# Transformer block with banded attention, head-softmax attention and routed experts

A Trainium2 kernel in raw Bass, and a series of changes to it. Each change is traced through the code, then its result is given.

The kernel normalises and transposes tokens held in SBUF, adds a banded attention and an attention whose softmax runs over the heads, routes tokens to experts after each of the two attentions, and stores the result. In `banded_attention`, each of 4 batches is cut into 11 query tiles of 100, with two head halves per tile. The tensor engine forms scores in PSUM, the vector engine takes the negated maximum, the scalar engine takes exponentials into `prob`, and the tensor engine transposes `prob` into `turned`, which the vector engine copies to `probT` for the product with the values. Finished tiles are divided into `on`, transposed into `outT` and copied to `attT`. In that stage a hand-over is a semaphore count that starts at `ONE` plus credits and is raised by the producing instruction.

## The inputs

The reference program's inputs, by name, type and shape:

~~~text
L0_attn_a_hidden_states: float32 [4, 1024, 128]
L0_attn_a_Wq: float32 [128, 128]
L0_attn_a_bq: float32 [128]
L0_attn_a_Wk: float32 [128, 128]
L0_attn_a_bk: float32 [128]
L0_attn_a_Wv: float32 [128, 128]
L0_attn_a_bv: float32 [128]
L0_attn_a_Wo: float32 [128, 128]
L0_attn_a_bo: float32 [128]
L0_attn_b_Wq: float32 [128, 128]
L0_attn_b_bq: float32 [128]
L0_attn_b_Wk: float32 [128, 128]
L0_attn_b_bk: float32 [128]
L0_attn_b_Wv: float32 [128, 128]
L0_attn_b_bv: float32 [128]
L0_attn_b_Wo: float32 [128, 128]
L0_attn_b_bo: float32 [128]
L0_ffn_gate_w: float32 [32, 128]
L0_ffn_gate_bias: float32 [32]
L0_ffn_expert_gate: float32 [32, 64, 128]
L0_ffn_expert_up: float32 [32, 64, 128]
L0_ffn_expert_down: float32 [32, 128, 64]
L0_ffn_shared_gate: float32 [128, 128]
L0_ffn_shared_up: float32 [128, 128]
L0_ffn_shared_down: float32 [128, 128]
~~~

## The kernel

This version passes the check below. Parts that the changes do not touch are left out, as marked.

~~~python
from contextlib import ExitStack
import numpy as np
import concourse.bass as bass
from concourse import mybir
F32 = mybir.dt.float32
F16 = mybir.dt.float16
BF16 = mybir.dt.bfloat16
ALU = mybir.AluOpType
ACT = mybir.ActivationFunctionType
AX = mybir.AxisListType
P = 128
B, S, E = 4, 1024, 128
T = B * S
NT = T // P
BT = S // P
NH, D = 16, 8
NG, GH = 4, 4
BLK = 512
NBLK = T // BLK
TB = BLK // P
SCALE = float(D) ** -0.5
EPS = 1e-5
CHUNK, LEFT = 10, 25
QT = 100
KW = QT + LEFT
NQT = -(-S // QT)
QPAD = NQT * QT
KPAD = QPAD + LEFT
HH = NH // 2
VA = D + 1
QS = 64
VSLOT = 32
NEXP, INTER = 32, 64
NPAIR = NEXP // 2
EGRP, EPG = 4, 8
TOPG = 2
ROUTED = 2.5
BIG = 1e30
WSCALE = 16.0
ASCALE = 4.0
NU = NPAIR + 1
ONE = 1
def tile_at(t, i):
    return t[:, bass.ds(i, 1), :].rearrange("p a e -> p (a e)")
# ... lines 45 to 51 left out
class Mem:
# ... lines 53 to 58 left out
    def sb(self, name, shape, dt=F32):
        return self.ctx.enter_context(self.nc.sbuf_tensor(f"{self.stage}_{name}", shape, dt))
    def ps(self, name, shape, dt=F32):
        return self.ctx.enter_context(self.nc.psum_tensor(f"{self.stage}_{name}", shape, dt))
    def sem(self, name, by=None, credits=0):
        s = self.ctx.enter_context(self.nc.semaphore(f"{self.stage}_{name}"))
        if by:
            self.sems.append((s, by, credits))
        return s
    def start(self, eng, name):
        for s, by, credits in self.sems:
            if by == name:
                eng.sem_inc(s, ONE + credits)
def product(pe, out, w, i, hi, lo, start=True, stop=True):
    pe.matmul(out, w[:, i, 0, :], hi, start=start, stop=False)
    pe.matmul(out, w[:, i, 0, :], lo, start=False, stop=False)
# ... lines 75 to 86 left out
        def _(sp):
            for dst, src in loads:
                sp.dma_start(dst, src).then_inc(weights_loaded, 16)
            for dst, src in pairs[1::2]:
                sp.dma_start(dst, src).then_inc(loaded, 16)
            sp.wait_ge(loaded, 16 * len(pairs))
        @block.scalar
        def _(act):
            act.dma_start(x[:, :, :], x_dram.rearrange("b (t p) e -> p (b t) e", p=P)).then_inc(x_loaded, 16)
            for dst, src in pairs[0::2]:
                act.dma_start(dst, src).then_inc(loaded, 16)
            act.wait_ge(weights_loaded, 16 * len(loads))
            for t in (bias_full, bias_high):
                last = act.activation(t[:, :, :, :], bias[:, :, :, :], ACT.Copy, scale=ASCALE)
            last.then_inc(high_ready, 1)
            for n, (parts, scale, _) in enumerate(weights):
                act.activation(parts[:, :, 0, :], whole[:, n, 0:parts.shape[1], :], ACT.Copy, scale=scale).then_inc(high_ready, 1)
        @block.vector
        def _(dve):
            dve.wait_ge(weights_loaded, 16 * len(loads))
            dve.wait_ge(loaded, 16 * len(pairs))
            dve.wait_ge(high_ready, 1)
            dve.scalar_tensor_tensor(c["bias_parts"][:, :, :, :], bias_high[:, :, :, :], c["bias_rows"][:, 0:1], bias_full[:, :, :, :],
                                     ALU.mult, ALU.add).then_inc(low_ready, 1)
            for n, (parts, scale, _) in enumerate(weights):
                dve.wait_ge(high_ready, n + 2)
                dve.scalar_tensor_tensor(parts[:, :, 1, :], whole[:, n, 0:parts.shape[1], :], scale, parts[:, :, 0, :],
                                         ALU.mult, ALU.subtract).then_inc(low_ready, 1)
            dve.wait_ge(x_loaded, 16)
def layernorm_transposed(nc, stage, c, x, xnT, pad=0, scores=None):
    with Mem(nc, stage) as m:
# ... lines 118 to 131 left out
        def _(dve):
            m.start(dve, "dve")
            L = Chain(dve, chain).link
            for t in range(NT):
                last = dve.bn_stats(stats[:, t, :], x[:, t, :])
            L(last)
            for t in range(NT):
                last = dve.bn_aggr(mv[:, t, :], stats[:, t, :])
            L(last)
            dve.tensor_scalar(std[:, :], mv[:, :, 1], EPS, None, ALU.add).then_inc(var_ready, 1)
            dve.wait_ge(std_ready, ONE + 1)
            L(dve.reciprocal(rstd[:, :], std[:, :]))
            def normalise(k, u):
                dve.wait_ge(turned_ready, ONE + k)
                for j in range(TB):
                    t = k * TB + j
                    last = dve.tensor_scalar(xn[:, u, j, :], tile_at(x, t), tile_at(mv, t)[:, 0:1], rstd[:, bass.ds(t, 1)], ALU.subtract, ALU.mult)
                last.then_inc(xn_ready, 1)
            def low_part(k, u):
                dve.wait_ge(high_ready, ONE + k + 1)
                at = bass.ds(k * BLK + pad, BLK)
                dve.tensor_tensor(xnT[:, 1, at], turned[:, u, :], xnT[:, 0, at],
                                  ALU.subtract).then_inc(low_ready, 1)
            def pair_of(k, last):
                for u in range(2):
                    if not (last and u == 1):
                        normalise(k + (u + 1), (u + 1) % 2)
                    low_part(k + u, u)
            normalise(0, 0)
            with dve.Fori(0, NBLK // 2 - 1) as pair:
                pair_of(pair * 2, False)
            pair_of(NBLK - 2, True)
        @block.tensor
        def _(pe):
            m.start(pe, "pe")
            def logits_of(k, u):
                pe.wait_ge(xs_ready, ONE + k + 2)
                pe.wait_ge(logits_read, ONE + k)
                for j in range(TB):
                    last = pe.matmul(logits[:, u, j * NEXP:(j + 1) * NEXP], xs[:, u, j * P:(j + 1) * P],
                                     c["gate_w"][:, :], start=(j == 0), stop=True, skip_group_check=True)
                last.then_inc(logits_ready, 1)
            def pair_of(k, first):
                for u in range(2):
                    pe.wait_ge(xn_ready, ONE + k + u + 1)
                    pe.wait_ge(low_ready, ONE + k + u)
                    for j in range(TB):
                        last = pe.transpose(turned[:, u, j * P:(j + 1) * P], xn[:, u, j, :], c["ident"][:, :])
                    last.then_inc(turned_ready, 1)
                    if scores is not None and not (first and u == 0):
                        logits_of(k + (u - 1), 1 - u)
            pair_of(0, True)
            with pe.Fori(1, NBLK // 2) as pair:
                pair_of(pair * 2, False)
            if scores is not None:
                logits_of(NBLK - 1, 1)
        @block.scalar
        def _(act):
            m.start(act, "act")
            act.wait_ge(var_ready, ONE + 1)
            act.activation(std[:, :], std[:, :], ACT.Sqrt).then_inc(std_ready, 1)
            if scores is not None:
                act.preload_act_table_set("sigmoid_and_others")
            def score_of(k, u):
                act.wait_ge(logits_ready, ONE + k + 1)
                act.activation(scores[:, bass.ds(k * TB, TB), :], logits[:, u, 0:TB * NEXP].rearrange("p (t e) -> p t e", t=TB),
                               ACT.Sigmoid).then_inc(logits_read, 1)
            def pair_of(k, first):
                for u in range(2):
                    act.wait_ge(turned_ready, ONE + k + u + 2)
                    if scores is not None:
                        act.activation(xs[:, u, :], turned[:, u, :], ACT.Copy).then_inc(xs_ready, 1)
                    act.activation(xnT[:, 0, bass.ds(k * BLK + (u * BLK + pad), BLK)], turned[:, u, :], ACT.Copy).then_inc(high_ready, 1)
                    if scores is not None and not (first and u == 0):
                        score_of(k + (u - 1), 1 - u)
            pair_of(0, True)
            with act.Fori(1, NBLK // 2) as pair:
                pair_of(pair * 2, False)
            if scores is not None:
                score_of(NBLK - 1, 1)
class Projections:
    UNITS = 2 * NG * (S // BLK)
    QUNITS = UNITS // 2
    RING = 4
    ON_ACT = 2
# ... lines 217 to 227 left out
    def unit(self, u):
        g, h = divmod(u // 2, S // BLK)
        return u % 2, g, h
    def clear_pads(self, pool, sem):
        n = 0
        for t, lo, hi in ((self.xnT, 0, self.pad), (self.xnT, self.pad + T, self.xnT.shape[2]), (self.HB, 0, self.hpad),
                          (self.HB, self.hpad + S, self.HB.shape[2]), (self.GR, 0, self.gpad), (self.GR, self.gpad + S, self.GR.shape[2])):
            if hi > lo:
                pool.memset(t[:, :, lo:hi], 0.0).then_inc(sem, 1)
                n += 1
        return n
    def on_pe(self, pe, b):
        for u in range(self.UNITS):
            kind, g, h = self.unit(u)
            at = bass.ds(b * S + (self.pad + h * BLK), BLK)
            bank = self.banks[u % self.RING]
            if u >= self.RING:
                pe.wait_ge(self.parts_done, ONE + b * self.UNITS + u - self.RING + 1)
            weight = (kind ^ self.by_head) * NG + g
            product(pe, bank, self.c[self.att + "parts"], weight, self.xnT[:, 0, at], self.xnT[:, 1, at], stop=False)
            pe.matmul(bank, self.c["bias_parts"][:, "ab".index(self.att[0]), weight, :], self.c["ones2"][:, :],
                      start=False, stop=True).then_inc(self.proj_ready, 1)
    def values_on_pe(self, pe, b, starts, rows, ready):
        w = self.c[self.att + "parts"]
        for i, start in enumerate(starts):
            bank, j = self.banks[i // TB], i % TB
            if j == 0:
                pe.wait_ge(self.parts_done, ONE + (b + 1) * self.UNITS - self.RING + i // TB + 1)
            at = bass.ds(b * S + start, rows)
            out = bank[0:rows, j * P:(j + 1) * P]
            pe.matmul(out, self.xnT[:, 0, at], w[:, 2 * NG, 0, :], start=(j == 0), stop=False, skip_group_check=True)
            pe.matmul(out, self.xnT[:, 0, at], w[:, 2 * NG, 1, :], start=False, stop=False, skip_group_check=True)
            last = pe.matmul(out, self.xnT[:, 1, at], w[:, 2 * NG, 0, :], start=False, stop=True, skip_group_check=True)
            if j == TB - 1 or i == len(starts) - 1:
                last.then_inc(ready, 1)
# ... lines 263 to 282 left out
                dve.wait_ge(self.heads_done, ONE + b * self.QUNITS + u // 2)
                buf = u // 2 % 2
                ch = Chain(dve, self.parts_ready, b * self.QUNITS + u // 2)
                ch.link(dve.scalar_tensor_tensor(self.parts[:, buf, :], high, self.low_rows[self.by_head][:, 0:1], whole, ALU.mult, ALU.add))
                for n4 in range(self.ON_ACT, GH):
                    last = dve.tensor_scalar(self.HB[:, GH * g + n4, self.hpad + h * BLK:self.hpad + (h + 1) * BLK], self.parts[:, buf, :],
                                             self.c["head_rows"][:, n4:n4 + 1], None, ALU.mult)
            else:
                last = dve.scalar_tensor_tensor(self.GR[:, g, self.gpad + h * BLK:self.gpad + (h + 1) * BLK],
                                                high, self.low_rows[1 - self.by_head][:, 0:1], whole, ALU.mult, ALU.add)
            last.then_inc(self.parts_done, 1)
def project_out(pe, c, att, out, attT, n):
    for j in range(TB):
        o = out[:, j * P:(j + 1) * P]
        pe.matmul(o, attT[:, (n * TB + j) * P:(n * TB + j + 1) * P], c[att + "WoT"][:, :], start=(j == 0), stop=False, skip_group_check=True)
        last = pe.matmul(o, c["ones"][0:1, :], c[att + "bo"][0:1, :], start=False, stop=True, skip_group_check=True)
    return last
def banded_attention(nc, c, x, xnT):
    NSTEP = 2 * NQT
    FRONT = NSTEP + 1
    NVG = -(-NQT // TB)
    with Mem(nc, "band") as m:
        score = m.ps("score", [P, 2, 2, BLK])
        turned = m.ps("turned", [P, 2, BLK])
        outp = m.ps("outp", [P, BLK])
        outT = m.ps("outT", [P, BLK])
        pr = Projections(m, c, "a_", xnT, "k", (LEFT, LEFT, 0), KPAD + QT, QPAD + QT, [score[:, u // 2, u % 2, :] for u in range(4)])
        vw = m.sb("vw", [P, NQT * NH, VA])
        shift = m.sb("shift", [P, 2, HH], BF16)
        prob = m.sb("prob", [P, 2, HH, KW])
        probT = m.sb("probT", [P, 2, HH, QT])
        rden = m.sb("rden", [P, NH])
        on = m.sb("on", [P, NH, D])
        attT = m.sb("attT", [P, QPAD])
        cleared, v_ready, v_done = m.sem("cleared", "pool"), m.sem("v_ready", "pe"), m.sem("v_done", "dve")
        score_ready, shift_ready, shifted = m.sem("score_ready", "pe"), m.sem("shift_ready", "dve"), m.sem("shifted", "pe")
        prob_ready, turned_ready = m.sem("prob_ready", "act"), m.sem("turned_ready", "pe", 1)
        probT_ready, half_done = m.sem("probT_ready", "dve"), m.sem("half_done", "pe", 1)
        on_ready, onT_ready, attT_ready = m.sem("on_ready", "dve"), m.sem("onT_ready", "pe"), m.sem("attT_ready", "act")
        proj_ready, added, chain, passed = m.sem("proj_o_ready", "pe"), m.sem("added", "dve"), m.sem("chain", "dve"), m.sem("pe_passed")
        block = m.ctx.enter_context(nc.Block())
        NCLEAR = 6
        @block.gpsimd
        def _(pool):
            m.start(pool, "pool")
            n = pr.clear_pads(pool, cleared)
            pool.memset(vw[:, :, D:VA], 1.0).then_inc(cleared, 1)
            assert n + 1 == NCLEAR
        @block.tensor
        def _(pe):
            m.start(pe, "pe")
            pe.wait_ge(cleared, ONE + NCLEAR)
            def scores_of(t, h):
                for k in range(2):
                    g = 2 * h + k
                    pe.matmul(score[0:QT, h, k, 0:GH * KW].rearrange("p (a w) -> p a w", a=GH), pr.GR[:, g, bass.ds(t * QT, QT)],
                              pr.HB[:, g * GH:(g + 1) * GH, bass.ds(t * QT, KW)], start=True, stop=False, skip_group_check=True)
                for k in range(2):
                    last = pe.matmul(score[0:QT, h, k, 0:GH * KW].rearrange("p (a w) -> p a w", a=GH), c["identb"][0:QT, 0:QT],
                                     tile_at(c["band"], t)[0:QT, :][:, None, :].broadcast_to([QT, GH, KW]),
                                     start=False, stop=False, skip_group_check=True)
                last.then_inc(score_ready, 1)
            def take_maximum(b, t, h):
                pe.wait_ge(shift_ready, ONE + b * FRONT + t * 2 + (h + 1))
                for k in range(2):
                    last = pe.matmul(score[0:QT, h, k, 0:GH * KW].rearrange("p (a w) -> p a w", a=GH), c["identb"][0:QT, 0:QT],
                                     shift[0:QT, h, k * GH:(k + 1) * GH][:, :, None].broadcast_to([QT, GH, KW]),
                                     start=False, stop=True, skip_group_check=True)
                last.then_inc(shifted, 1)
            def turn(step, h):
                pe.wait_ge(prob_ready, ONE + step + 1)
                pe.wait_ge(probT_ready, ONE + step)
                for j in range(HH):
                    last = pe.transpose(turned[0:KW, j // GH, (j % GH) * QT:(j % GH + 1) * QT],
                                        prob[0:QT, h, j, :], c["ident"][0:QT, 0:QT])
                last.then_inc(turned_ready, 1)
            def attend(step, tile, t, h):
                pe.wait_ge(probT_ready, ONE + step + 1)
                if h == 0:
                    pe.wait_ge(on_ready, ONE + tile)
                for j in range(HH):
                    n = HH * h + j
                    last = pe.matmul(outp[0:QT, n * VA:(n + 1) * VA], probT[0:KW, h, j, :], tile_at(vw, t * NH + n)[0:KW, :],
                                     start=(n == 0), stop=True, skip_group_check=True)
                last.then_inc(half_done, 1)
            def turn_output(tile):
                pe.wait_ge(on_ready, ONE + tile + 1)
                pe.wait_ge(attT_ready, ONE + tile)
                pe.transpose(outT[:, 0:QT], on[0:QT, :, :].rearrange("p n d -> p (n d)"),
                             c["ident"][0:QT, 0:QT]).then_inc(onT_ready, 1)
            def tile_of(b, t, first):
                step, tile = b * NSTEP + t * 2, b * NQT + t
                pe.wait_ge(prob_ready, ONE + step)
                scores_of(t, 1)
                take_maximum(b, t, 0)
                if not first:
                    turn(step - 1, 1)
                    attend(step - 2, tile - 1, t - 1, 0)
                pe.wait_ge(prob_ready, ONE + step + 1)
                scores_of(t + 1, 0)
                take_maximum(b, t, 1)
                turn(step, 0)
                if not first:
                    attend(step - 1, tile - 1, t - 1, 1)
                    turn_output(tile - 1)
            with pe.Fori(0, B) as b:
                pe.wait_ge(shift_ready, ONE + b * FRONT)
                pr.on_pe(pe, b)
                pr.values_on_pe(pe, b, [w * QT for w in range(NQT)], KW, v_ready)
                pe.wait_ge(pr.parts_done, ONE + (b + 1) * pr.UNITS)
                pe.wait_ge(pr.heads_done, ONE + (b + 1) * pr.QUNITS + 2)
                pe.wait_ge(v_done, ONE + (b + 1) * NVG)
                pe.wait_ge(added, ONE + b * 2)
                scores_of(0, 0)
                tile_of(b, 0, True)
                with pe.Fori(1, NQT) as t:
                    tile_of(b, t, False)
                end, last_tile = (b + 1) * NSTEP, (b + 1) * NQT - 1
                turn(end - 1, 1)
                attend(end - 2, last_tile, NQT - 1, 0)
                attend(end - 1, last_tile, NQT - 1, 1)
                turn_output(last_tile)
                pe.wait_ge(attT_ready, ONE + (b + 1) * NQT)
                for n, o in enumerate((outp, outT)):
                    project_out(pe, c, "a_", o, attT, n).then_inc(proj_ready, 1)
        @block.scalar
        def _(act):
            m.start(act, "act")
            def exponentials(step, h):
                act.wait_ge(shifted, ONE + step + 1)
                act.wait_ge(turned_ready, ONE + step)
                act.activation(prob[0:QT, h, :, :].rearrange("p (k a) w -> p k (a w)", k=2),
                               score[0:QT, h, :, 0:GH * KW], ACT.Exp, scale=SCALE / ASCALE ** 2).then_inc(prob_ready, 1)
            def copy_output(tile, t):
                act.wait_ge(onT_ready, ONE + tile + 1)
                act.activation(attT[:, bass.ds(t * QT, QT)], outT[:, 0:QT], ACT.Copy).then_inc(attT_ready, 1)
            with act.Fori(0, B) as b:
                pr.on_act(act, b)
                for h in range(2):
                    exponentials(b * NSTEP + h, h)
                act.wait_ge(proj_ready, ONE + b * 2)
                with act.Fori(1, NQT) as t:
                    for h in range(2):
                        exponentials(b * NSTEP + t * 2 + h, h)
                    copy_output(b * NQT + t - 1, t - 1)
                copy_output((b + 1) * NQT - 1, NQT - 1)
        @block.vector
        def _(dve):
            m.start(dve, "dve")
            def largest(b, front, h):
                dve.wait_ge(score_ready, ONE + front + 1)
                dve.wait_ge(shift_ready, ONE + front)
                dve.tensor_reduce(shift[0:QT, h, :].rearrange("p (k a) -> p k a", k=2),
                                  score[0:QT, h, :, 0:GH * KW].rearrange("p k (a w) -> p k a w", a=GH),
                                  AX.X, ALU.max, negate=True).then_inc(shift_ready, 1)
            def copy_turned(step, h):
                dve.wait_ge(turned_ready, ONE + step + 2)
                dve.wait_ge(half_done, ONE + step)
                dve.tensor_copy(probT[0:KW, h, :, :].rearrange("p (k a) q -> p k (a q)", k=2),
                                turned[0:KW, :, 0:GH * QT]).then_inc(probT_ready, 1)
            def divide(tile):
                dve.wait_ge(half_done, ONE + 2 * tile + 3)
                dve.wait_ge(on_ready, ONE + tile)
                o = outp[0:QT, 0:NH * VA].rearrange("p (n v) -> p n v", v=VA)
                ch = Chain(dve, chain, tile)
                ch.link(dve.reciprocal(rden[0:QT, :], o[:, :, D]))
                dve.wait_ge(onT_ready, ONE + tile)
                dve.tensor_tensor(on[0:QT, :, :], o[:, :, 0:D], rden[0:QT, :][:, :, None].broadcast_to([QT, NH, D]),
                                  ALU.mult).then_inc(on_ready, 1)
            def tile_of(b, t, first):
                step, tile, front = b * NSTEP + t * 2, b * NQT + t, b * FRONT + t * 2
                largest(b, front + 1, 1)
                if not first:
                    copy_turned(step - 1, 1)
                largest(b, front + 2, 0)
                copy_turned(step, 0)
                if not first:
                    divide(tile - 1)
            with dve.Fori(0, B) as b:
                dve.wait_ge(onT_ready, ONE + b * NQT)
                pr.on_dve(dve, b)
                for g in range(NVG):
                    n = min(TB, NQT - g * TB)
                    dve.wait_ge(v_ready, ONE + b * NVG + g + 1)
                    for j in range(n):
# ... lines 468 to 472 left out
                largest(b, b * FRONT, 0)
                tile_of(b, 0, True)
                with dve.Fori(1, NQT) as t:
                    tile_of(b, t, False)
                copy_turned((b + 1) * NSTEP - 1, 1)
                divide((b + 1) * NQT - 1)
                for n, o in enumerate((outp, outT)):
                    dve.wait_ge(proj_ready, ONE + b * 2 + n + 1)
                    xt = x[:, bass.ds(b * BT + n * TB, TB), :]
                    dve.tensor_tensor(xt, xt, o[:, :].rearrange("p (t e) -> p t e", t=TB), ALU.add).then_inc(added, 1)
def head_softmax_attention(nc, c, x, xnT):
    NQ = S // P
    UB = NQ * BT
    FRONT = 2 * UB + 1
    NVG = BT // TB
    LAG, RING = 2, 4
    ON_DVE = 14
    with Mem(nc, "head") as m:
# ... lines 491 to 500 left out
        lnd = m.sb("lnd", [P, P])
        outT = m.sb("outT", [P, S])
        cleared, v_ready, v_done = m.sem("cleared", "pool"), m.sem("v_ready", "pe"), m.sem("v_done", "dve")
        score_ready, shift_ready, shifted = m.sem("score_ready", "pe"), m.sem("shift_ready", "dve"), m.sem("shifted", "pe")
        ex_ready, den_ready = m.sem("ex_ready", "act"), m.sem("den_ready", "pe", 1)
        quarter_ready, rest_ready = m.sem("quarter_ready", "pool"), m.sem("rest_ready", "pool", 1)
        recip_ready, prob_ready = m.sem("recip_ready", "act", 1), m.sem("prob_ready", "dve", 1)
        av_done, outT_ready = m.sem("av_done", "pe", RING - 1), m.sem("outT_ready", "act")
        proj_ready, added = m.sem("proj_o_ready", "pe"), m.sem("added", "dve")
        vs_cleared = m.sem("vs_cleared", "dve")
        act_chain, pool_chain = m.sem("act_chain", "act"), m.sem("pool_chain", "pool")
        block = m.ctx.enter_context(nc.Block())
        NCLEAR = 1
        @block.gpsimd
        def _(pool):
            m.start(pool, "pool")
            n = pr.clear_pads(pool, cleared)
            assert n == NCLEAR
            def sum_heads(unit, kt):
                e, hf = ex[:, kt % RING, :, :], half[:, kt % 2, :, :]
                ch = Chain(pool, pool_chain, unit)
                pool.wait_ge(ex_ready, ONE + 2 * unit + 2)
                pool.wait_ge(den_ready, ONE + unit)
                ch.link(pool.tensor_tensor(hf, e[:, 0:8, :], e[:, 8:16, :], ALU.add))
                pool.tensor_tensor(hf[:, 0:4, :], hf[:, 0:4, :], hf[:, 4:8, :], ALU.add).then_inc(quarter_ready, 1)
            def weigh_rest(unit, kt):
                pool.wait_ge(recip_ready, ONE + unit + 2)
                e = ex[:, kt % RING, ON_DVE:, :]
                pool.tensor_tensor(e, e, recip[:, kt % 2, :][:, None, :].broadcast_to([P, NH - ON_DVE, P]),
                                   ALU.mult).then_inc(rest_ready, 1)
            def chunk_of(b, q, first):
                for kt in range(BT):
                    unit = b * UB + q * BT + kt
                    sum_heads(unit, kt)
                    if not (first and kt < LAG):
                        weigh_rest(unit - LAG, (kt - LAG) % BT)
            with pool.Fori(0, B) as b:
                chunk_of(b, 0, True)
                with pool.Fori(1, NQ) as q:
                    chunk_of(b, q, False)
                for kt in range(BT - LAG, BT):
                    weigh_rest(b * UB + (UB - BT + kt), kt)
        @block.tensor
        def _(pe):
            m.start(pe, "pe")
            pe.wait_ge(cleared, ONE + NCLEAR)
            def scores_of(q, s):
                kt, h = divmod(s % (2 * BT), 2)
                cols = q * P + (s // (2 * BT)) * P + h * QS
                for g in range(NG):
                    last = pe.matmul(score[:, s % 2, g // 2, (g % 2) * GH * QS:(g % 2 + 1) * GH * QS].rearrange("p (a w) -> p a w", a=GH),
                                     pr.GR[:, g, kt * P:(kt + 1) * P], pr.HB[:, g * GH:(g + 1) * GH, bass.ds(cols, QS)],
                                     start=(g % 2 == 0), stop=False, skip_group_check=True)
                last.then_inc(score_ready, 1)
            def attend(unit, chunk, kt):
                pe.wait_ge(prob_ready, ONE + unit + 2)
                pe.wait_ge(rest_ready, ONE + unit + 2)
                if kt == 0:
                    pe.wait_ge(outT_ready, ONE + chunk)
                for n in range(NH):
                    g, n4 = divmod(n, GH)
                    at = n * VSLOT + VSLOT - D - n4 * D
                    last = pe.matmul(outp[g * 32:(g + 1) * 32, 0:P], vs[:, kt, at:at + 32], ex[:, kt % RING, n, :],
                                     start=(kt == 0 and n4 == 0), stop=(kt == BT - 1 and n4 == GH - 1), skip_group_check=True)
                last.then_inc(av_done, 1)
            def denominator_of(unit, kt):
# ... lines 567 to 570 left out
                last.then_inc(den_ready, 1)
            def chunk_of(b, q, first):
                for s in range(2 * BT):
                    kt = s // 2
# ... lines 575 to 578 left out
                    for k in range(2):
                        last = pe.matmul(score[:, s % 2, k, :].rearrange("p (a w) -> p a w", a=NH // 2), c["identb"][:, :],
                                         shift[:, s % 2, :][:, None, :].broadcast_to([P, NH // 2, QS]),
                                         start=False, stop=True, skip_group_check=True)
                    last.then_inc(shifted, 1)
                    if s % 2 == 0 and not (first and kt < LAG):
                        denominator_of(unit - LAG, (kt - LAG) % BT)
                    if s % 2 == 1 and not (first and kt < LAG + 1):
                        back = (kt - LAG - 1) % BT
                        attend(unit - (LAG + 1), b * NQ + q - (1 if kt < LAG + 1 else 0), back)
            with pe.Fori(0, B) as b:
                pe.wait_ge(shift_ready, ONE + b * FRONT)
                pr.on_pe(pe, b)
# ... lines 592 to 596 left out
                scores_of(0, 0)
                chunk_of(b, 0, True)
                with pe.Fori(1, NQ) as q:
                    chunk_of(b, q, False)
                for kt in range(BT - LAG, BT):
                    denominator_of(b * UB + (UB - BT + kt), kt)
                for kt in range(BT - LAG - 1, BT):
                    attend(b * UB + (UB - BT + kt), b * NQ + NQ - 1, kt)
                pe.wait_ge(outT_ready, ONE + (b + 1) * NQ)
                for n, o in enumerate((outp, spare)):
                    project_out(pe, c, "b_", o, outT, n).then_inc(proj_ready, 1)
        @block.scalar
        def _(act):
            m.start(act, "act")
            act.preload_act_table_set("natural_log_exp_and_others")
            def reciprocal_of(unit, kt):
                ch = Chain(act, act_chain, unit)
                act.wait_ge(den_ready, ONE + unit + 2)
                act.wait_ge(prob_ready, ONE + unit)
                act.wait_ge(rest_ready, ONE + unit)
                ch.link(act.activation(lnd[:, :], den[:, kt % 2, 0:P], ACT.Ln))
                act.activation(recip[:, kt % 2, :], lnd[:, :], ACT.Exp, scale=-1.0).then_inc(recip_ready, 1)
            def copy_out(chunk, col):
                act.wait_ge(av_done, ONE + chunk * BT + BT + RING - 1)
                act.activation(outT[:, col], outp[:, 0:P], ACT.Copy).then_inc(outT_ready, 1)
            def chunk_of(b, q, first):
                for kt in range(BT):
                    unit = b * UB + q * BT + kt
                    for h in range(2):
                        act.wait_ge(shifted, ONE + 2 * unit + h + 1)
                        if h == 0:
                            act.wait_ge(av_done, ONE + unit)
                        act.activation(ex[:, kt % RING, :, h * QS:(h + 1) * QS],
                                       score[:, h, :, :].rearrange("p k (a w) -> p (k a) w", a=NH // 2),
                                       ACT.Exp, scale=SCALE / ASCALE ** 2).then_inc(ex_ready, 1)
                        if h == 0 and not (first and kt < LAG):
                            act.wait_ge(recip_ready, ONE + unit - LAG + 1)
                            reciprocal_of(unit - LAG, (kt - LAG) % BT)
                    if kt == LAG + 1 and not first:
                        copy_out(b * NQ + q - 1, bass.ds(q * P - P, P))
            with act.Fori(0, B) as b:
                pr.on_act(act, b)
                act.wait_ge(proj_ready, ONE + b * 2)
                chunk_of(b, 0, True)
                with act.Fori(1, NQ) as q:
                    chunk_of(b, q, False)
                for kt in range(BT - LAG, BT):
                    unit = b * UB + (UB - BT + kt)
                    act.wait_ge(recip_ready, ONE + unit + 1)
                    reciprocal_of(unit, kt)
                copy_out(b * NQ + NQ - 1, slice((NQ - 1) * P, NQ * P))
        @block.vector
        def _(dve):
            m.start(dve, "dve")
            dve.memset(vs[:, :, :], 0.0).then_inc(vs_cleared, 1)
            dve.wait_ge(vs_cleared, ONE + 1)
            def largest(front, s):
                dve.wait_ge(score_ready, ONE + front + 1)
                dve.wait_ge(shift_ready, ONE + front)
                dve.tensor_reduce(shift[:, s % 2, :], score[:, s % 2, :, :].rearrange("p k (a w) -> p w k a", a=NH // 2),
                                  AX.XY, ALU.max, negate=True).then_inc(shift_ready, 1)
            def weigh(unit, kt):
                dve.wait_ge(recip_ready, ONE + unit + 2)
                e = ex[:, kt % RING, 0:ON_DVE, :]
                dve.tensor_tensor(e, e, recip[:, kt % 2, :][:, None, :].broadcast_to([P, ON_DVE, P]), ALU.mult).then_inc(prob_ready, 1)
            def chunk_of(b, q, first):
                for s in range(2 * BT):
                    kt = s // 2
                    largest(b * FRONT + q * (2 * BT) + (s + 1), s + 1)
                    if s % 2 == 1 and not (first and kt < LAG):
                        weigh(b * UB + q * BT + kt - LAG, (kt - LAG) % BT)
            with dve.Fori(0, B) as b:
                dve.wait_ge(av_done, ONE + b * UB + RING - 1)
                pr.on_dve(dve, b)
                for g in range(NVG):
                    dve.wait_ge(v_ready, ONE + b * NVG + g + 1)
                    for j in range(TB):
                        last = dve.scalar_tensor_tensor(
                            vs[:, g * TB + j, 0:NH * VSLOT].rearrange("p (n s) -> p n s", n=NH)[:, :, VSLOT - D:],
                            pr.banks[g][:, j * E:(j + 1) * E].rearrange("p (n d) -> p n d", n=NH), 1 / ASCALE,
                            c["b_bv"][:, :].rearrange("p (n d) -> p n d", n=NH), ALU.mult, ALU.add)
                    last.then_inc(v_done, 1)
                largest(b * FRONT, 0)
                chunk_of(b, 0, True)
                with dve.Fori(1, NQ) as q:
                    chunk_of(b, q, False)
                for kt in range(BT - LAG, BT):
                    weigh(b * UB + (UB - BT + kt), kt)
                for n, o in enumerate((outp, spare)):
                    dve.wait_ge(proj_ready, ONE + b * 2 + n + 1)
                    xt = x[:, bass.ds(b * BT + n * TB, TB), :]
                    dve.tensor_tensor(xt, xt, o[:, :].rearrange("p (t e) -> p t e", t=TB), ALU.add).then_inc(added, 1)
def route(nc, stage, c, sc, wT):
    with Mem(nc, stage) as m:
# ... lines 691 to 702 left out
        def _(dve):
            m.start(dve, "dve")
            L = Chain(dve, chain).link
# ... lines 706 to 756 left out
        def _(pe):
            m.start(pe, "pe")
            pe.wait_ge(w3_ready, ONE + 1)
            with pe.Fori(0, NBLK // 2) as pair:
                k = pair * 2
                for u in range(2):
                    pe.wait_ge(pt_read, ONE + k + u)
                    for j in range(TB):
                        last = pe.matmul(pt[0:3 * NEXP, u, j * P:(j + 1) * P], tile_at(w3, k * TB + (u * TB + j)), c["identb"][:, :],
                                         start=(j == 0), stop=True, skip_group_check=True)
                    last.then_inc(pt_ready, 1)
        @block.scalar
        def _(act):
            m.start(act, "act")
            with act.Fori(0, NBLK // 2) as pair:
                k = pair * 2
                for u in range(2):
                    act.wait_ge(pt_ready, ONE + k + u + 1)
                    act.activation(wT[0:3 * NEXP, bass.ds(k * BLK + u * BLK, BLK)], pt[0:3 * NEXP, u, :], ACT.Copy).then_inc(pt_read, 1)
def experts(nc, stage, c, x, xnT, wT):
    UNITS = 2 * NU
# ... lines 778 to 823 left out
        def _(act):
            m.start(act, "act")
            act.preload_act_table_set("silu_and_others")
            with act.Fori(0, NBLK // 2) as pair:
                k, unit = pair * 2, pair * UNITS
                for g in range(UNITS + 2):
                    if g < UNITS:
                        act.wait_ge(gate_ready, ONE + unit + (g + 1))
                        act.wait_ge(h_ready, ONE + unit + g)
                        act.activation(sg[:, g % 2, :], gate[:, g % 2, :], ACT.Silu, scale=1 / WSCALE).then_inc(sg_ready, 1)
                    if 1 <= g < UNITS + 1:
                        act.wait_ge(h_ready, ONE + unit + (g + 1))
                        act.wait_ge(down_done, ONE + unit + (g - 1))
                        act.activation(h_parts[:, (g - 1) % 2, 0, :], h2[:, (g - 1) % 2, :], ACT.Copy).then_inc(high_ready, 1)
                    if g - 1 in (NU, UNITS):
                        done = (g - 1) // NU
                        act.wait_ge(down_done, ONE + unit + (done * NU + 1))
                        act.wait_ge(back_ready, ONE + k + (done - 1))
                        act.activation(dT[:, :], down[:, :], ACT.Copy, scale=1 / WSCALE).then_inc(dT_ready, 1)
        @block.vector
        def _(dve):
            m.start(dve, "dve")
            def hidden(links, unit, g):
                ch = Chain(dve, chain, links)
                dve.wait_ge(sg_ready, ONE + unit + 1)
                dve.wait_ge(up_ready, ONE + unit + 1)
                dve.wait_ge(low_ready, ONE + unit)
                sgu, upu, h = sg[:, g % 2, :], up[:, g % 2, :], h2[:, g % 2, :]
                if g % NU < NPAIR:
                    dve.wait_ge(h_ready, ONE + unit + 1)
                    ch.link(dve.tensor_tensor(h1[:, :], sgu, upu, ALU.mult))
                    dve.tensor_tensor(h, h1[:, :], wide[:, g % 2, :], ALU.mult).then_inc(h_ready, 1)
                else:
                    dve.scalar_tensor_tensor(h, sgu, 1 / WSCALE, upu, ALU.mult, ALU.mult).then_inc(h_ready, 1)
            def low_part(unit, g):
                dve.wait_ge(high_ready, ONE + unit + 1)
                dve.wait_ge(down_done, ONE + unit)
                dve.tensor_tensor(h_parts[:, g % 2, 1, :], h2[:, g % 2, :], h_parts[:, g % 2, 0, :], ALU.subtract).then_inc(low_ready, 1)
            with dve.Fori(0, NBLK // 2) as pair:
                k, unit = pair * 2, pair * UNITS
                for g in range(UNITS + 4):
                    if g < UNITS:
                        hidden(pair * (2 * NPAIR) + (g - g // NU), unit + g, g)
                    if 1 <= g < UNITS + 1:
                        low_part(unit + (g - 1), g - 1)
                    if g - 3 in (NU, UNITS):
                        done = k + ((g - 3) // NU - 1)
                        dve.wait_ge(back_ready, ONE + done + 1)
                        xt = x[:, bass.ds(done * TB, TB), :]
                        dve.tensor_tensor(xt, xt, back[:, :].rearrange("p (t e) -> p t e", t=TB), ALU.add).then_inc(added, 1)
# ... lines 874 to 878 left out
        def _(sp):
            sp.dma_start(out.rearrange("b (t p) e -> p (b t) e", p=P), x[:, :, :]).then_inc(stored, 16)
            sp.wait_ge(stored, 16)
SHAPES = {
# ... lines 883 to 889 left out
WEIGHTS = {
# ... lines 891 to 896 left out
ROWS = ("gate_bias", "a_bv", "b_bv")
def build(nc, drams, x_dram, out):
    with ExitStack() as ctx:
        c = {n: ctx.enter_context(nc.sbuf_tensor(f"c_{n}", s, dt)) for n, (s, dt) in SHAPES.items()}
        x = ctx.enter_context(nc.sbuf_tensor("x_tokens", [P, NT, E], F32))
# ... lines 902 to 905 left out
        for n in WEIGHTS:
            c[n] = ctx.enter_context(nc.sbuf_tensor(f"c_{n}", [P, WEIGHTS[n][0], 2, P], F16))
        c["bias_parts"] = ctx.enter_context(nc.sbuf_tensor("c_bias_parts", [2, 2, 2 * NG, P], F16))
# ... lines 909 to 962 left out
def kernel(**inputs):
# ... lines 964 to 988 left out
    for n in d:
        v = np.ascontiguousarray(d[n])
        arrays["in_" + n] = v
        drams[n] = nc.dram_tensor("in_" + n, v.shape, mybir.dt.from_np(v.dtype), kind="ExternalInput").ap()
    arrays["in_x"] = x
    x_dram = nc.dram_tensor("in_x", x.shape, F32, kind="ExternalInput").ap()
    out = nc.dram_tensor("out_x", x.shape, F32, kind="ExternalOutput").ap()
# ... lines 996 to 999 left out
~~~

## The check

Each version is built for the chip and then run in the instruction-level simulator with its race detector on. The run must end, and the outputs must be finite and agree with the reference within bounds. A version can fail by a data race (a PSUM bank conflict among them), a semaphore race, a deadlock, NaN or inf, wrong values, a read of memory that it has not written, or a refusal by the build. The simulator fills memory that was never written with NaN and refuses most reads of bytes that still belong to an earlier tile.

## Change 1, to the kernel above

~~~diff
--- before.py
+++ after.py
@@ -301,6 +301,7 @@
     NSTEP = 2 * NQT
     FRONT = NSTEP + 1
     NVG = -(-NQT // TB)
+    WAIT_SHIFT, WAIT_PROB = 3, 5
     with Mem(nc, "band") as m:
         score = m.ps("score", [P, 2, 2, BLK])
         turned = m.ps("turned", [P, 2, BLK])
@@ -314,6 +315,7 @@
         rden = m.sb("rden", [P, NH])
         on = m.sb("on", [P, NH, D])
         attT = m.sb("attT", [P, QPAD])
+        warm = m.sb("warm", [P, 2 * P], BF16)
         cleared, v_ready, v_done = m.sem("cleared", "pool"), m.sem("v_ready", "pe"), m.sem("v_done", "dve")
         score_ready, shift_ready, shifted = m.sem("score_ready", "pe"), m.sem("shift_ready", "dve"), m.sem("shifted", "pe")
         prob_ready, turned_ready = m.sem("prob_ready", "act"), m.sem("turned_ready", "pe", 1)
@@ -321,13 +323,14 @@
         on_ready, onT_ready, attT_ready = m.sem("on_ready", "dve"), m.sem("onT_ready", "pe"), m.sem("attT_ready", "act")
         proj_ready, added, chain, passed = m.sem("proj_o_ready", "pe"), m.sem("added", "dve"), m.sem("chain", "dve"), m.sem("pe_passed")
         block = m.ctx.enter_context(nc.Block())
-        NCLEAR = 6
+        NCLEAR = 7
         @block.gpsimd
         def _(pool):
             m.start(pool, "pool")
             n = pr.clear_pads(pool, cleared)
             pool.memset(vw[:, :, D:VA], 1.0).then_inc(cleared, 1)
-            assert n + 1 == NCLEAR
+            pool.memset(warm[:, :], 0.0).then_inc(cleared, 1)
+            assert n + 2 == NCLEAR
         @block.tensor
         def _(pe):
             m.start(pe, "pe")
@@ -342,6 +345,9 @@
                                      tile_at(c["band"], t)[0:QT, :][:, None, :].broadcast_to([QT, GH, KW]),
                                      start=False, stop=False, skip_group_check=True)
                 last.then_inc(score_ready, 1)
+            def keep_clock(n):
+                for _ in range(n):
+                    pe.matmul(turned[:, 0, 0:2 * P], c["identb"][:, :], warm[:, :], start=True, stop=True, skip_group_check=True)
             def take_maximum(b, t, h):
                 pe.wait_ge(shift_ready, ONE + b * FRONT + t * 2 + (h + 1))
                 for k in range(2):
@@ -350,8 +356,9 @@
                                      start=False, stop=True, skip_group_check=True)
                 last.then_inc(shifted, 1)
             def turn(step, h):
+                pe.wait_ge(probT_ready, ONE + step)
+                keep_clock(WAIT_PROB)
                 pe.wait_ge(prob_ready, ONE + step + 1)
-                pe.wait_ge(probT_ready, ONE + step)
                 for j in range(HH):
                     last = pe.transpose(turned[0:KW, j // GH, (j % GH) * QT:(j % GH + 1) * QT],
                                         prob[0:QT, h, j, :], c["ident"][0:QT, 0:QT])
~~~

The change adds a zeroed tile `warm` and, in `turn`, moves the `probT_ready` wait first and follows it with `keep_clock` matmuls into `turned`, ahead of the `prob_ready` wait. Two things are to be checked: whether the `probT_ready` count means that `copy_turned` has finished reading `turned` before `keep_clock` writes it, and whether the transposes replace every element of `turned` that `copy_turned` later reads.

The one reader of `turned` is the `tensor_copy` in `copy_turned`, which carries `.then_inc(probT_ready, 1)` itself, one per step. `turn` opens with a wait for `ONE + step`, so the copies of steps 0 to `step - 1` have completed. `copy_turned(step, h)` waits for `turned_ready` at `ONE + step + 2`; with one credit, that is the increment on the last transpose of this same `turn`. The Trainium skill's page "TensorE: Matmul & The Clock Gate" states that matmuls start and complete in program order, so PE alone touches `turned` from the wait to that increment. Both waits already preceded the transposes and no increment lies between them, so their new order closes no circle.

`keep_clock` leaves zeros on 128 partitions in columns 0 to 255 of the first bank. The eight transposes write 125 partitions, at columns 0, 100, 200 and 300 of each bank, 100 columns apiece. `copy_turned` reads `turned[0:KW, :, 0:GH * QT]`, exactly those 125 partitions and 400 columns. The same transposes already replaced the previous step's values there, so no zero survives into `probT`.

Verdict: it passes the check.

Result: the version passed the check.

## Change 2, on top of change 1

~~~diff
--- before.py
+++ after.py
@@ -301,7 +301,7 @@
     NSTEP = 2 * NQT
     FRONT = NSTEP + 1
     NVG = -(-NQT // TB)
-    WAIT_SHIFT, WAIT_PROB = 3, 5
+    WAIT_PROB = 5
     with Mem(nc, "band") as m:
         score = m.ps("score", [P, 2, 2, BLK])
         turned = m.ps("turned", [P, 2, BLK])
@@ -356,9 +356,9 @@
                                      start=False, stop=True, skip_group_check=True)
                 last.then_inc(shifted, 1)
             def turn(step, h):
-                pe.wait_ge(probT_ready, ONE + step)
                 keep_clock(WAIT_PROB)
                 pe.wait_ge(prob_ready, ONE + step + 1)
+                pe.wait_ge(probT_ready, ONE + step)
                 for j in range(HH):
                     last = pe.transpose(turned[0:KW, j // GH, (j % GH) * QT:(j % GH + 1) * QT],
                                         prob[0:QT, h, j, :], c["ident"][0:QT, 0:QT])
~~~

The change drops `WAIT_SHIFT` and, in `turn`, moves the `probT_ready` wait from before the `keep_clock` matmuls to after the `prob_ready` wait. Two things are to be checked: whether `copy_turned`'s read of `turned` for the previous step is complete before `keep_clock` writes there, and whether both waits still stand before the transposes that fill `turned` from `prob`.

`copy_turned` reads `turned` on DVE and raises `probT_ready` when done. In batch 0, PE's first tile ends with `turn(0, 0)`, whose last transpose releases `copy_turned(0, 0)`. PE goes on to trip `t = 1`, `step = 2`: it waits for two `prob_ready` increments, issues `scores_of(1, 1)`, and `take_maximum` waits for `shift_ready` at `ONE + 3`. Then `turn(1, 1)` begins with `keep_clock(WAIT_PROB)`. DVE's order is three `largest` calls, then `copy_turned(0, 0)`, so the third `shift_ready` increment precedes the copy. The two exponentials that PE awaited do not wait for the copy either. Nothing holds the extra matmuls back, and they write the first bank of `turned` while DVE may be reading it. They could also replace columns 0 to 255 of step 0's transposed values with zeros.

Both waits do stand ahead of the transposes: `prob_ready` covers this step's `prob`, and `probT_ready` at `ONE + step` covers the previous copy. They do not guard `keep_clock`, because its five matmuls into the same bank have been issued before either wait. PE's write and DVE's read of `turned` are left unordered.

Verdict: it fails with a data race.

Result: the version failed with a data race.

~~~text
PsumBankConflict: PSUM bank conflict (core 0): DVE READ(band_turned) and the earlier PE WRITE(band_turned) both use PSUM bank 4, partitions 0-31, and nothing orders them: the earlier instruction is PE instruction #168 and engine DVE is only synchronized with PE instructions through #158. Two engines may not access one 2048-byte PSUM bank within the same 32-partition quadrant at the same time, reads included and whether or not their bytes overlap (here partitions 0-127 on PE and 0-124 on DVE): the bank is one single-ported RAM per partition and the hardware does not arbitrate. On trn2 the NEFF runs to completion and NRT reports TRAINIUM_NC_ERROR_TYPE_PSUM_COLLISION (NRT_EXEC_COMPLETED_WITH_ERR, code 1004), a colliding read can return corrupted data and a colliding Activation or DVE write is mostly dropped; measured for every pairing of a PE write, an Activation read or write and a DVE read or write in one block, clean across quadrants and across banks. Order the two with a semaphore wait, or put them on different banks. (neuron-cc's scheduler fences such pairs, in a pass concourse does not run; Tile serializes the accesses to each PSUM bank.)
[cut]
~~~

## Change 3, to the kernel above

~~~diff
--- before.py
+++ after.py
@@ -629,11 +629,11 @@
                         act.activation(ex[:, kt % RING, :, h * QS:(h + 1) * QS],
                                        score[:, h, :, :].rearrange("p k (a w) -> p (k a) w", a=NH // 2),
                                        ACT.Exp, scale=SCALE / ASCALE ** 2).then_inc(ex_ready, 1)
+                        if h == 0 and kt == LAG + 1 and not first:
+                            copy_out(b * NQ + q - 1, bass.ds(q * P - P, P))
                         if h == 0 and not (first and kt < LAG):
                             act.wait_ge(recip_ready, ONE + unit - LAG + 1)
                             reciprocal_of(unit - LAG, (kt - LAG) % BT)
-                    if kt == LAG + 1 and not first:
-                        copy_out(b * NQ + q - 1, bass.ds(q * P - P, P))
             with act.Fori(0, B) as b:
                 pr.on_act(act, b)
                 act.wait_ge(proj_ready, ONE + b * 2)
~~~

The change moves `copy_out` in `head_softmax_attention` from after both halves of `kt == LAG + 1` to just after the first half's exponential, ahead of `reciprocal_of`. Two things are to be checked: whether the `av_done` count that `copy_out` awaits is reachable without scalar-engine work placed after it, and whether the next chunk's first `attend` waits on `outT_ready` before it writes `outp`.

With `BT = 8`, `LAG = 2` and three credits on `av_done`, `copy_out` for chunk `q - 1` awaits all eight `attend` calls of that chunk. PE's `chunk_of` issues the last of them, `back = (2 - 3) % 8 = 7`, at the end of `s = 5`. The exponential now in front of `copy_out` has `kt = 3`, `h = 0` and waits for `shifted` at `ONE + 2 * unit + 1`, raised by the matmuls of `s = 6`. PE completes matmuls in program order, so the `av_done` count already stands when ACT reaches `copy_out`. Nothing placed after it, `reciprocal_of(unit - LAG, ...)` included, is needed.

The next chunk's first `attend` comes at `s = 7` with `back = 0` and chunk `b * NQ + q`. Its branch `if kt == 0:` waits for `outT_ready` at `ONE + chunk`, so every earlier chunk's `copy_out` has finished reading `outp`. That copy needs no later `attend`, so the wait is met. `project_out` fills 512 fp32 columns of `outp`, a whole 2 KiB bank, so work on `score` and `den` during the copy lies in other banks.

Verdict: it passes the check.

Result: the version passed the check.
